# A change to a kernel

A Trainium2 kernel in raw Bass. Each change is traced through the code before it is run; then its result is given, and at the end why.

## The inputs

From the reference program:

~~~python
kernel_name = 'mk_adaln_d2_jaxref_r4_f7faf7'
~~~

The reference program's inputs, by name, type and shape:

~~~text
L0_attn_x: float32 [8, 512, 256]
L0_attn_Wqkv: float32 [768, 256]
L0_attn_Wproj: float32 [256, 256]
L0_attn_bproj: float32 [256]
L0_ffn_centroids: float32 [8, 256]
L0_ffn_ln_g: float32 [8, 256]
L0_ffn_ln_b: float32 [8, 256]
L0_ffn_w1: float32 [8, 1024, 256]
L0_ffn_b1: float32 [8, 1024]
L0_ffn_w2: float32 [8, 256, 1024]
L0_ffn_b2: float32 [8, 256]
L0_c: float32 [8, 256]
L0_wmod: float32 [256, 1536]
L1_attn_Wq: float32 [256, 256]
L1_attn_Wk: float32 [256, 256]
L1_attn_Wv: float32 [256, 256]
L1_attn_Wfc: float32 [256, 256]
L1_ffn_Wg: float32 [256, 8]
L1_ffn_W1: float32 [8, 256, 512]
L1_ffn_W2: float32 [8, 512, 256]
L1_c: float32 [8, 256]
L1_wmod: float32 [256, 1536]
~~~

## The kernel

This version passes the check below. Parts that the changes do not touch are left out, as marked.

~~~python
from contextlib import ExitStack
import numpy as np
import concourse.bass as bass
from concourse import mybir
ALU = mybir.AluOpType
ACT = mybir.ActivationFunctionType
AX = mybir.AxisListType
F32 = mybir.dt.float32
I32 = mybir.dt.int32
U32 = mybir.dt.uint32
P = 128
B, S, D = 8, 512, 256
T = B * S
NT = T // P
TB = S // P
C = D // P
H, HD = 16, 16
E = 8
F0, F1 = 1024, 512
NTILE = NT + E - 1
# ... lines 21 to 24 left out
SA, CA, GA, SB_, CB, GB = range(6)
def constants():
    p = np.arange(P)
    ident = np.eye(P)
    before = (p[:, None] < p[None, :])
    ones = np.ones((P, P))
    blocks = (p[:, None] // HD == p[None, :] // HD)
    iota_e = np.tile(np.arange(E) - E, (P, 1))
    restart = np.tile((np.arange(E * NT) % NT != 0), (P, 1))
# ... lines 34 to 38 left out
N_CONST = 4 * P + E + E * NT + NTILE + 1
def two_layer_kernel(nc, a, dbg=None):
    ctx = ExitStack()
    with ctx:
# ... lines 43 to 46 left out
        x = sbuf("x", NT * D)
        rows = sbuf("rows", NT * D)
        wlo = sbuf("wlo", 16384)
# ... lines 50 to 52 left out
        key = sbuf("key", NT * E)
        slot_i = sbuf("slot_i", NT, I32)
        weight = sbuf("weight", NT)
# ... lines 56 to 63 left out
        psall = ctx.enter_context(nc.psum_tensor("psall", [P, 8 * 512], F32))
# ... lines 65 to 67 left out
        key3 = key[:, :].rearrange("p (t e) -> p t e", e=E)
        modT4 = modT[:, :].rearrange("p (l j b) -> p l j b", l=2, b=B)
        vs4 = vs[:, :].rearrange("p (k c n) -> p k c n", k=TB, c=C)
        ident, before, ones, blocks = (cst[:, i * P:(i + 1) * P] for i in range(4))
        iota_e = cst[:, 4 * P:4 * P + E]
        restart = cst[:, 4 * P + E:4 * P + E + E * NT]
# ... lines 74 to 84 left out
        mod_d = nc.dram_tensor("mod_rows", [B, 2 * 6 * D], F32).ap()
        slots_in = nc.dram_tensor("slots_in", [NTILE * P, D], F32).ap()
        slots_out = nc.dram_tensor("slots_out", [NTILE * P, D], F32).ap()
        s_x, s_cst, s_w1, s_w2, s_wa, s_modbc = (sem(n) for n in ("s_x", "s_cst", "s_w1", "s_w2", "s_wa", "s_modbc"))
        s_zero, s_scat, s_l1w, s_bias = (sem(n) for n in ("s_zero", "s_scat", "s_l1w", "s_bias"))
# ... lines 90 to 106 left out
        def settle(eng):
            eng.nop(nofuse=True)
# ... lines 109 to 112 left out
        cv = Carve(whi)
# ... lines 114 to 122 left out
        with nc.Block() as block:
            @block.sync
            def _(eng):
# ... lines 126 to 131 left out
                eng.dma_start(wlo[:, :], a["w1"]).then_inc(s_w1, 16)
# ... lines 133 to 137 left out
            def _(eng):
                eng.wait_ge(s_c, 32)
                eng.activation(sgm, cT, ACT.Exp, scale=-1.0).then_inc(s_e, 1)
# ... lines 141 to 182 left out
        def stats(eng, ch, tiles):
            settle(eng)
# ... lines 185 to 187 left out
            settle(eng)
# ... lines 189 to 198 left out
        cv = Carve(whi)
# ... lines 200 to 204 left out
        hT = cv(C * S).rearrange("p (c n) -> p c n", c=C)
# ... lines 206 to 211 left out
        oT = fk.rearrange("p (c n) -> p c n", c=C)
        rr = vs[:, 0:0]
        tg = nb3
        kvm = [key[:, 0:0]] * 2
# ... lines 216 to 223 left out
        names = ("mv std n nT hT q kv eq ek phiq phik kvo kvm att oT pr xa mv2 std2 h hTT hT2 aff affc gp mv3 std3 n2")
        ev = {n: sem("a_" + n) for n in names.split()}
        with nc.Block() as block:
# ... lines 227 to 236 left out
            def _(eng):
# ... lines 238 to 242 left out
                with eng.Fori(0, B) as b:
                    ch.loop(b, 30)
                    xt = [x3[:, bass.ds(b * TB + k, 1), :].rearrange("p o d -> p (o d)") for k in range(TB)]
# ... lines 246 to 269 left out
                    for c in range(C):
                        last = eng.tensor_tensor(oT[:, c, :], ps[c][:, :], nb[:, c * S:(c + 1) * S], ALU.mult)
                    last.then_inc(ev["oT"], 1)
                    eng.wait_ge(ev["oT"], b + 1)
# ... lines 274 to 278 left out
                    def mb(j):
                        return modbc[:, bass.ds(b, 1), j, :].broadcast_to([P, TB, D])
                    xb = x3[:, bass.ds(b * TB, TB), :]
                    ch.do(eng.tensor_tensor(nb3, nb3, mb(0), ALU.mult))
                    ch.do(eng.tensor_tensor(xb, xb, nb3, ALU.add))
                    stats(eng, ch, xt).then_inc(ev["mv2"], 1)
# ... lines 285 to 292 left out
                    ch.put(normalize(eng, ch, [rows3[:, bass.ds(b * TB + k, 1), :].rearrange("p o d -> p (o d)")
                                               for k in range(TB)], nbk))
                    eng.wait_ge(ev["aff"], b + 1)
                    settle(eng)
                    ch.put(eng.tensor_copy(key3[:, bass.ds(b * TB, TB), :].rearrange("p k e -> p (k e)"), ps[2][:, 0:TB * E]))
# ... lines 298 to 304 left out
            def _(eng):
                with eng.Fori(0, B) as b:
                    def mT(part, c):
                        return modT4[:, 0, 2 * part + c, bass.ds(b, 1)]
# ... lines 309 to 311 left out
                    settle(eng)
                    for c in range(C):
                        last = eng.activation(hT[:, c, :], ps[c][:, :], ACT.Identity, scale=mT(CA, c), bias=mT(SA, c))
                    last.then_inc(ev["hT"], 1)
                    eng.wait_ge(ev["q"], b + 1)
                    for c in range(C):
                        last = eng.activation(fq3[:, c, :], ps[2 + c][:, :], ACT.Exp)
                    last.then_inc(ev["eq"], 1)
                    for k in range(TB):
                        eng.wait_ge(ev["kv"], b * TB + (k + 1))
                        eng.activation(vs4[:, k, :, 0:P], ps[4 + k][:, D:2 * D].rearrange("p (c n) -> p c n", c=C), ACT.Copy)
                        eng.activation(fk3[:, k, :], ps[4 + k][:, 0:D], ACT.Exp).then_inc(ev["ek"], 1)
                    eng.wait_ge(ev["mv2"], b + 1)
# ... lines 325 to 328 left out
                    for c in range(C):
                        last = eng.activation(hT[:, c, :], ps[c][:, :], ACT.Copy)
                    last.then_inc(ev["hT2"], 1)
            @block.tensor
            def _(eng):
                eng.wait_ge(s_cst, 16)
                eng.wait_ge(s_wa, 64)
                with eng.Fori(0, B) as b:
# ... lines 337 to 341 left out
                    eng.wait_ge(ev["hT"], b + 1)
                    for j in range(C):
                        for c in range(C):
                            last = eng.matmul(ps[2 + j][:, :], wqkv[:, c, j * P:(j + 1) * P], hT[:, c, :], start=c == 0, stop=c == C - 1)
                    last.then_inc(ev["q"], 1)
                    for k in range(TB):
                        for c in range(C):
                            last = eng.matmul(ps[4 + k][:, :], hT[:, c, k * P:(k + 1) * P], wqkv[:, c, D:3 * D], start=c == 0, stop=c == C - 1)
# ... lines 350 to 361 left out
                    eng.wait_ge(ev["oT"], b + 1)
                    for k in range(TB):
                        for c in range(C):
                            last = eng.matmul(ps[6 + k // 2][:, (k % 2) * D:(k % 2 + 1) * D], oT[:, c, k * P:(k + 1) * P], wproj[:, c, :],
# ... lines 366 to 373 left out
                    for k in range(TB):
                        for c in range(C):
                            last = eng.matmul(ps[2][:, k * E:(k + 1) * E], hT[:, c, k * P:(k + 1) * P], cent[:, c, :], start=c == 0, stop=c == C - 1)
                    last.then_inc(ev["aff"], 1)
        cv = Carve(whi)
        onehot, eqx, rank, tt, incl, tmp = (cv(NT * E) for _ in range(6))
        gtx, thr_b, sel = (cv(NT * E) for _ in range(3))
        mx, amin, anyt = cv(NT), cv(NT), cv(NT)
# ... lines 382 to 390 left out
        def prefix_pe(eng, src):
            eng.matmul(ps[0][:, 0:NT * E], before, src, start=True, stop=True)
            return eng.matmul(ps[1][:, 0:NT * E], ones, src, start=True, stop=True)
        def prefix_dve(eng, ch):
            ch.do(eng.tensor_copy(tt.rearrange("p (e t) -> p e t", e=E), ps[1][:, 0:NT * E].rearrange("p (t e) -> p e t", e=E)))
            ch.do(eng.tensor_tensor_scan(incl, restart, tt, 0.0, ALU.mult, ALU.add))
            ch.do(eng.tensor_tensor(tt, incl, tt, ALU.subtract))
            ch.do(eng.tensor_tensor(te(rank), te(ps[0][:, 0:NT * E]), et_as_te(tt), ALU.add))
        def choose(eng, ch):
            ch.do(eng.tensor_reduce(mx, key3, AX.X, ALU.max))
            ch.do(eng.tensor_tensor(te(eqx), key3, bc_last(mx, E), ALU.is_ge))
            ch.do(eng.tensor_tensor(te(eqx), te(eqx), bc_mid(iota_e, NT), ALU.mult))
            ch.do(eng.tensor_reduce(amin, te(eqx), AX.X, ALU.min))
            return eng.tensor_tensor(te(onehot), bc_mid(iota_e, NT), bc_last(amin, E), ALU.is_equal)
        def place(eng, ch):
            prefix_dve(eng, ch)
            total = incl.rearrange("p (e t) -> p e t", e=E)[:, :, NT - 1]
# ... lines 408 to 413 left out
            ch.do(eng.tensor_tensor(te(rank), te(rank), bc_mid(tiles_f, NT), ALU.add))
# ... lines 415 to 421 left out
        def scatter_rows(eng, first):
            for t in range(NT):
                eng.indirect_dma_start(slots_in, bass.IndirectOffsetOnAxis(slot_i[:, t:t + 1].bitcast(U32), 0), rows3[:, t, :], None,
                                       bounds_check=NTILE * P - 1, oob_is_err=False).then_inc(s_scat, 16)
            eng.wait_ge(s_scat, 16 * (first + NT))
        p_one, p_pre, p_mx, p_exp, p_plan = (sem(n) for n in ("p_one", "p_pre", "p_mx", "p_exp", "p_plan"))
        with nc.Block() as block:
# ... lines 429 to 439 left out
            def _(eng):
                eng.wait_ge(p_one, 1)
                eng.activation(weight[:, :], mx, ACT.Exp, scale=-1.0).then_inc(p_exp, 1)
# ... lines 443 to 450 left out
        class Tile:
            def __init__(self, i, at):
                self.j, self.par, self.pairs = i * 2 + at, at % 2, i + at // 2
                self.static = isinstance(i, int)
            def after(self, n):
                return not self.static or self.j >= n
        def pipeline(eng, stages, head, count=NTILE):
# ... lines 458 to 461 left out
            for at in range(head):
                step(0, at)
            pairs = (count - head) // 2
            with eng.Fori(0, pairs) as i:
                for k in range(2):
                    step(i, head + k)
            for at in range(head + 2 * pairs, count + max(lag for lag, _ in stages)):
                step(0, at)
        def expert_stage(tag, cv, w_up, w_down, nf, prep_in, hidden_act, finish, waits):
# ... lines 471 to 482 left out
            head = 6
            def expert_of(eng, t):
                return eng.value_load(tile_expert[0:1, bass.ds(t.j, 1)], min_val=0, max_val=E - 1)
            with nc.Block() as block:
                @block.sync
                def _(eng):
                    waits(eng, "sync")
                    def load(t):
                        if t.after(2):
                            eng.wait_ge(e_["tin"], t.j - 1)
                        eng.dma_start(xin[t.par], in_d[bass.ds(t.j, 1)].rearrange("o p d -> p (o d)")).then_inc(s_in[t.par], 16)
                    pipeline(eng, [(0, load)], head)
                @block.gpsimd
                def _(eng):
                    def store(t):
                        eng.wait_ge(e_["out"], t.j + 1)
                        eng.dma_start(out_d[bass.ds(t.j, 1)].rearrange("o p d -> p (o d)"), fout[t.par]).then_inc(s_st[t.par], 16)
                    pipeline(eng, [(3, store)], head)
                    for par in range(2):
                        eng.wait_ge(s_st[par], 16 * ((NTILE + 1 - par) // 2))
                @block.tensor
                def _(eng):
                    waits(eng, "tensor")
                    def turn_in(t):
                        eng.wait_ge(s_in[t.par], (t.pairs + 1) * 16)
                        if t.after(1):
                            eng.wait_ge(e_["inT"], t.j)
                        for c in range(C):
                            last = eng.transpose(b_in[:, c * P:(c + 1) * P], xin[t.par][:, c * P:(c + 1) * P], ident)
                        last.then_inc(e_["tin"], 1)
                    def up(t):
                        e = expert_of(eng, t)
                        eng.wait_ge(e_["inT"], t.j + 1)
                        if t.after(1):
                            eng.wait_ge(e_["hid"], t.j)
                        for n in range(nbank):
                            for c in range(C):
                                last = eng.matmul(b_up[n][:, :], inT[t.par][:, c * P:(c + 1) * P],
                                                  w_up[:, bass.ds(e, 1), c, n * 512:(n + 1) * 512].rearrange("p o n -> p (o n)"),
                                                  start=c == 0, stop=c == C - 1)
                        last.then_inc(e_["up"], 1)
                    def turn(t):
                        eng.wait_ge(e_["hid"], t.j + 1)
                        if t.after(1):
                            eng.wait_ge(e_["act"], t.j)
                        for f in range(nf):
                            last = eng.transpose(b_tr[f // 4][:, (f % 4) * P:(f % 4 + 1) * P], hid[t.par][:, f * P:(f + 1) * P], ident)
                        last.then_inc(e_["tr"], 1)
                    def down(t):
                        e = expert_of(eng, t)
                        eng.wait_ge(e_["act"], t.j + 1)
                        if t.after(2):
                            eng.wait_ge(e_["out"], t.j - 1)
                        for f in range(nf):
                            last = eng.matmul(b_dn[t.par][:, 0:D], hidT[t.par][:, f * P:(f + 1) * P],
                                              w_down[:, bass.ds(e, 1), f, :].rearrange("p o n -> p (o n)"),
                                              start=f == 0, stop=f == nf - 1)
                        last.then_inc(e_["dn"], 1)
                    pipeline(eng, [(0, turn_in), (1, up), (2, turn), (3, down)], head)
                @block.scalar
                def _(eng):
                    waits(eng, "scalar")
                    def act_in(t):
                        e = expert_of(eng, t)
                        eng.wait_ge(e_["tin"], t.j + 1)
                        if t.after(2):
                            eng.wait_ge(e_["up"], t.j - 1)
                        settle(eng)
                        prep_in(eng, e, inT[t.par], b_in).then_inc(e_["inT"], 1)
                    def act_hidden(t):
                        e = expert_of(eng, t)
                        eng.wait_ge(e_["tr"], t.j + 1)
                        if t.after(2):
                            eng.wait_ge(e_["dn"], t.j - 1)
                        settle(eng)
                        hidden_act(eng, e, hidT[t.par], b_tr).then_inc(e_["act"], 1)
                    pipeline(eng, [(0, act_in), (2, act_hidden)], head)
                @block.vector
                def _(eng):
                    waits(eng, "vector")
                    def copy_hidden(t):
                        eng.wait_ge(e_["up"], t.j + 1)
                        if t.after(2):
                            eng.wait_ge(e_["tr"], t.j - 1)
                        for n in range(nbank):
                            last = eng.tensor_copy(hid[t.par][:, n * 512:(n + 1) * 512], b_up[n][:, :])
                        last.then_inc(e_["hid"], 1)
                    def out_rows(t):
                        e = expert_of(eng, t)
                        eng.wait_ge(e_["dn"], t.j + 1)
                        if t.after(2):
                            eng.wait_ge(s_st[t.par], t.pairs * 16)
                        finish(eng, e, fout[t.par], b_dn[t.par]).then_inc(e_["out"], 1)
                    pipeline(eng, [(1, copy_hidden), (3, out_rows)], head)
        cv = Carve(rows)
        g0T = cv(C * E).rearrange("p (c e) -> p c e", c=C)
        be0T = cv(C * E).rearrange("p (c e) -> p c e", c=C)
        b1T = cv(F0 // P * E).rearrange("p (f e) -> p f e", e=E)
        b2bc = cv(E * D).rearrange("p (e d) -> p e d", e=E)
        def waits0(eng, who):
            if who == "sync":
                eng.dma_start(whi[:, :], a["w2"]).then_inc(s_w2, 16)
                eng.dma_start(g0T, a["ln_gT"]).then_inc(s_bias, 16)
                eng.dma_start(be0T, a["ln_bT"]).then_inc(s_bias, 16)
                eng.dma_start(b1T, a["b1T"]).then_inc(s_bias, 16)
                eng.dma_start(b2bc, a["b2"].unsqueeze(0).broadcast_to([P, E, D])).then_inc(s_bias, 16)
            else:
                eng.wait_ge(s_bias, 64)
                if who == "tensor":
                    eng.wait_ge(s_w1, 16)
                    eng.wait_ge(s_w2, 16)
        def prep0(eng, e, dst, bank):
            for c in range(C):
                last = eng.activation(dst[:, c * P:(c + 1) * P], bank[:, c * P:(c + 1) * P], ACT.Identity,
                                      scale=g0T[:, c, bass.ds(e, 1)], bias=be0T[:, c, bass.ds(e, 1)])
            return last
        def relu0(eng, e, dst, banks):
            for f in range(F0 // P):
                last = eng.activation(dst[:, f * P:(f + 1) * P], banks[f // 4][:, (f % 4) * P:(f % 4 + 1) * P], ACT.Relu,
                                      bias=b1T[:, f, bass.ds(e, 1)])
            return last
        def finish0(eng, e, dst, bank):
            return eng.tensor_tensor(dst, bank[:, 0:D], b2bc[:, bass.ds(e, 1), :].rearrange("p o d -> p (o d)"), ALU.add)
        expert_stage("f0", cv, wlo[:, :].rearrange("p (e c n) -> p e c n", e=E, c=C),
                     whi[:, :].rearrange("p (e f n) -> p e f n", e=E, n=D), F0 // P, prep0, relu0, finish0, waits0)
        GR = P // 8
        cv = Carve(whi)
        modbc = cv(B * 4 * D).rearrange("p (b j d) -> p b j d", b=B, d=D)
        wqkv1 = cv(C * 3 * D).rearrange("p (c n) -> p c n", c=C)
        wfc = cv(C * D).rearrange("p (c n) -> p c n", c=C)
        wg = cv(C * E).rearrange("p (c e) -> p c e", c=C)
# ... lines 614 to 627 stand in the diff
        ln1, ln2 = ((small[:, o:o + 6], small[:, o + 6:o + 8], small[:, o + 8:o + 9]) for o in (0, 16))
        mx1, rs1 = small[:, 32:48], small[:, 48:64]
        b_s = psall[:, 0:4 * 512].rearrange("p (g n) -> p g n", g=GR)
        b_qk, b_turn, b_o, b_v = ps[4], ps[5], ps[6], ps[7]
        b_pv = b_o[:, 0:GR * (HD + 1)].rearrange("p (g n) -> p g n", g=GR)
# ... lines 633 to 639 stand in the diff
                self.t, self.par, self.pairs, self.b = i * 4 + at, at % 2, i * 2 + at // 2, i + at // 4
                self.static = isinstance(i, int)
            def after(self, n):
                return not self.static or self.t >= n
            def wait(self, eng, s, ahead):
                if self.after(-ahead):
# ... lines 646 to 652 stand in the diff
                        stage(Token(i, at - lag))
            for at in range(head):
                step(0, at)
            with eng.Fori(0, (NT - head) // 4) as i:
                for k in range(4):
                    step(i, head + k)
            for at in range(NT, NT + max(lag for lag, _ in stages)):
                step(0, at)
        names = "f mv1 rs1 n nT hT qkv qke qo ss comp msk sub ex et pv oc tO oT pr mv2 rs2 h h1r tH h1T lg key gi"
        c_ = {n: sem("c_" + n) for n in names.split()}
        s_gat = [sem(f"s_gat{i}") for i in range(2)]
        s_qst, s_qld, s_vld, s_ost, s_old = (sem(n) for n in ("s_qst", "s_qld", "s_vld", "s_ost", "s_old"))
        s_vone, s_ebz = sem("s_vone"), sem("s_ebz")
        with nc.Block() as block:
            @block.sync
            def _(eng):
                eng.dma_start(wqkv1, a["wqkv1"]).then_inc(s_wa, 16)
                eng.dma_start(wfc, a["wfc"]).then_inc(s_wa, 16)
# ... lines 671 to 693 stand in the diff
                    eng.dma_start(o_d[t.par].rearrange("(g t) (h d) -> (t h) g d", g=GR, d=HD), oc).then_inc(s_ost, 16)
                    eng.wait_ge(s_ost, t.t * 16 + 16)
# ... lines 696 to 702 stand in the diff
                eng.memset(vp[1][:, :, HD:HD + 1], 1.0).then_inc(s_vone, 1)
                eng.memset(ebd[0], 0.0)
                eng.memset(ebd[1], 0.0).then_inc(s_ebz, 1)
                eng.wait_ge(s_wa, 128)
                def gather(t):
                    if t.after(2):
                        eng.wait_ge(c_["f"], t.t - 1)
                    eng.tensor_copy(idx[t.par][:, :], slot_i[:, bass.ds(t.t, 1)]).then_inc(c_["gi"], 1)
                    eng.wait_ge(c_["gi"], t.t + 1)
                    settle(eng)
                    eng.indirect_dma_start(fin[t.par], None, slots_out, bass.IndirectOffsetOnAxis(idx[t.par][:, :].bitcast(U32), 0),
# ... lines 714 to 722 stand in the diff
                eng.wait_ge(s_modbc, 128)
                s_d = {n: sem("cd_" + n) for n in "t1 x1 b1 t2 x2 b2 n2a n2b mx rc".split()}
                def then(t, name, ins):
                    ins.then_inc(s_d[name], 1)
                    eng.wait_ge(s_d[name], t.t + 1)
                def xt(t):
                    return x3[:, bass.ds(t.t, 1), :].rearrange("p o d -> p (o d)")
                def mb(t, j):
                    return modbc[:, bass.ds(t.b, 1), j, :].rearrange("p o d -> p (o d)")
                def moments(t, ln, names, done):
                    settle(eng)
                    then(t, names, eng.bn_stats(ln[0], xt(t)))
                    settle(eng)
                    eng.bn_aggr(ln[1], ln[0]).then_inc(c_[done], 1)
                def add_experts(t):
                    eng.wait_ge(s_gat[t.par], t.pairs * 16 + 16)
                    then(t, "t1", eng.scalar_tensor_tensor(tmp1, fin[t.par], weight[:, bass.ds(t.t, 1)], mb(t, 0), ALU.mult, ALU.mult))
                    eng.tensor_tensor(xt(t), xt(t), tmp1, ALU.add).then_inc(c_["f"], 1)
                    eng.wait_ge(c_["f"], t.t + 1)
                    moments(t, ln1, "b1", "mv1")
                def add_attention(t):
                    eng.wait_ge(c_["pr"], t.t + 1)
                    then(t, "t2", eng.tensor_tensor(tmp2, b_pr, mb(t, 1), ALU.mult))
                    then(t, "x2", eng.tensor_tensor(xt(t), xt(t), tmp2, ALU.add))
                    moments(t, ln2, "b2", "mv2")
                def norm1(t):
                    eng.wait_ge(c_["rs1"], t.t + 1)
                    if t.after(1):
                        eng.wait_ge(c_["nT"], t.t)
                    eng.tensor_scalar(n1, xt(t), ln1[1][:, 0:1], ln1[2], ALU.subtract, ALU.mult).then_inc(c_["n"], 1)
                def norm2(t):
                    eng.wait_ge(c_["rs2"], t.t + 1)
                    if t.after(1):
                        eng.wait_ge(c_["h1r"], t.t)
                        eng.wait_ge(c_["tH"], t.t)
                    then(t, "n2a", eng.tensor_scalar(h1s, xt(t), ln2[1][:, 0:1], ln2[2], ALU.subtract, ALU.mult))
                    then(t, "n2b", eng.tensor_tensor(h1s, h1s, mb(t, 2), ALU.mult))
                    eng.tensor_tensor(h1s, h1s, mb(t, 3), ALU.add).then_inc(c_["h"], 1)
                def keep_logits(t):
                    eng.wait_ge(c_["lg"], t.t + 1)
# ... lines 763 to 769 stand in the diff
                def turn_exp(t):
                    eng.wait_ge(c_["ex"], t.t + 1)
                    if t.after(2):
                        eng.wait_ge(c_["pv"], t.t - 1)
                    else:
# ... lines 775 to 781 stand in the diff
                    if t.after(1):
# ... lines 783 to 790 stand in the diff
                eng.preload_act_table_set("natural_log_exp_and_others")
                def rstd_of(t, n, ln, mv_name, done):
                    eng.wait_ge(c_[mv_name], t.t + 1)
                    eng.activation(ln[2], ln[1][:, 1:2], ACT.Ln, bias=eps_t[:, :]).then_inc(s_l[n], 1)
                    eng.wait_ge(s_l[n], t.t + 1)
                    eng.activation(ln[2], ln[2], ACT.Exp, scale=-0.5).then_inc(c_[done], 1)
                def rstd1(t):
                    rstd_of(t, 0, ln1, "mv1", "rs1")
                def rstd2(t):
                    rstd_of(t, 1, ln2, "mv2", "rs2")
                def shift_h(t):
                    eng.wait_ge(c_["nT"], t.t + 1)
                    if t.after(1):
                        eng.wait_ge(c_["qkv"], t.t)
                    settle(eng)
                    for c in range(C):
                        last = eng.activation(hTk[:, c * P:(c + 1) * P], b_turn[:, c * P:(c + 1) * P], ACT.Identity,
                                              scale=modT4[:, 1, 2 * CA + c, bass.ds(t.b, 1)], bias=modT4[:, 1, 2 * SA + c, bass.ds(t.b, 1)])
                    last.then_inc(c_["hT"], 1)
                def copy_oT(t):
                    eng.wait_ge(c_["tO"], t.t + 1)
                    if t.after(1):
                        eng.wait_ge(c_["pr"], t.t)
# ... lines 814 to 830 stand in the diff
                        eng.wait_ge(s_qst, t.t * 32)
                    eng.activation(qkT, b_qk[:, :], ACT.Copy)
                    eng.activation(vrow, b_v[:, 0:D], ACT.Copy).then_inc(c_["qke"], 1)
                def keep_h(t):
                    eng.wait_ge(c_["h"], t.t + 1)
                    settle(eng)
                    eng.activation(rows3[:, bass.ds(t.t, 1), :].rearrange("p o d -> p (o d)"), h1s, ACT.Copy).then_inc(c_["h1r"], 1)
                    eng.wait_ge(c_["tH"], t.t + 1)
                    if t.after(1):
                        eng.wait_ge(c_["lg"], t.t)
# ... lines 841 to 848 stand in the diff
                def scores(t):
                    eng.wait_ge(c_["qo"], t.t + 1)
# ... lines 851 to 863 stand in the diff
                def turn_o(t):
                    eng.wait_ge(s_old, t.t * 16 + 16)
                    t.wait(eng, c_["h1T"], -2)
                    for c in range(C):
                        last = eng.transpose(b_turn[:, D + c * P:D + (c + 1) * P], orow[:, c * P:(c + 1) * P], ident)
                    last.then_inc(c_["tO"], 1)
                def qkv(t):
# ... lines 871 to 877 stand in the diff
                    for c in range(C):
                        last = eng.matmul(b_v[:, 0:D], hTk[:, c * P:(c + 1) * P], wqkv1[:, c, 2 * D:3 * D], start=c == 0, stop=c == C - 1)
# ... lines 880 to 886 stand in the diff
                def weigh(t):
                    eng.wait_ge(c_["et"], t.t + 1)
                    eng.wait_ge(s_vld, t.t * 16 + 16)
                    if t.after(1):
                        eng.wait_ge(c_["oc"], t.t)
                    t.wait(eng, c_["key"], -4)
                    for g in range(GR):
                        last = eng.matmul(b_pv[:, g, :], ebd[t.par][:, g, :], vp[t.par][:, g, :], start=True, stop=True)
# ... lines 895 to 901 stand in the diff
                def logits(t):
                    eng.wait_ge(c_["h1T"], t.t + 1)
                    t.wait(eng, c_["oc"], 3)
# ... lines 905 to 917 stand in the diff
                ch = Chain(eng, "s_vq")
                ch.do(eng.tensor_reduce(mx, key3, AX.X, ALU.max))
                eng.tensor_tensor(key3, key3, bc_last(mx, E), ALU.subtract).then_inc(q_sub, 1)
                eng.wait_ge(q_exp, 1)
                ch.do(eng.tensor_reduce(mx, key3, AX.X, ALU.add))
                ch.do(eng.reciprocal(mx, mx))
                ch.do(eng.tensor_tensor(key3, key3, bc_last(mx, E), ALU.mult))
                ch.put(eng.memset(thr, 0))
                ch.put(eng.memset(bit, 1 << (PROB_BITS - 1)))
                ch.sync()
                with eng.Fori(0, PROB_BITS) as i:
                    ch.loop(i, 5)
                    ch.do(eng.tensor_tensor(cand, thr, bit, ALU.bitwise_or))
                    ch.do(eng.tensor_tensor(te(tmp), key3, bc_mid(cand_f, NT), ALU.is_ge))
                    eng.tensor_reduce(part, te(tmp).rearrange("p t e -> p e t"), AX.X, ALU.add).then_inc(q_part, 1)
                    eng.wait_ge(q_cnt, i + 1)
                    ch.do(eng.scalar_tensor_tensor(add_i, ps[0][:, 0:E], float(CAP), bit, ALU.is_ge, ALU.mult))
                    ch.put(eng.tensor_tensor(thr, thr, add_i, ALU.bitwise_or))
                    ch.put(eng.tensor_scalar(bit, bit, 1, None, ALU.logical_shift_right))
                    ch.sync()
                    ch.end(PROB_BITS)
                ch.do(eng.tensor_tensor(te(gtx), key3, bc_mid(thr_f, NT), ALU.is_gt))
                eng.tensor_reduce(part, te(gtx).rearrange("p t e -> p e t"), AX.X, ALU.add).then_inc(q_gt, 1)
                eng.tensor_tensor(te(sel), key3, bc_mid(thr_f, NT), ALU.is_equal).then_inc(q_eq, 1)
                eng.wait_ge(q_pe, 1)
                ch.do(eng.tensor_scalar(ngt, ps[2][:, 0:E], -1.0, float(CAP), ALU.mult, ALU.add))
                prefix_dve(eng, ch)
                ch.do(eng.tensor_tensor(te(rank), te(rank), bc_mid(ngt, NT), ALU.is_lt))
                eng.wait_ge(q_eq, 1)
                ch.do(eng.tensor_tensor(sel, sel, rank, ALU.mult))
                ch.do(eng.tensor_tensor(sel, sel, gtx, ALU.add))
                ch.do(eng.tensor_reduce(anyt, te(sel), AX.X, ALU.max))
                ch.do(eng.tensor_tensor(tmp, key[:, :], sel, ALU.mult))
                ch.do(eng.scalar_tensor_tensor(tmp, sel, -1.0, tmp, ALU.add, ALU.add))
                ch.do(eng.tensor_tensor(te(tmp), te(tmp), bc_last(anyt, E), ALU.mult))
                ch.do(eng.tensor_scalar(anyt, anyt, -1.0, 1.0, ALU.mult, ALU.add))
                ch.do(eng.tensor_tensor(key3, key3, bc_last(anyt, E), ALU.mult))
                ch.do(eng.tensor_tensor(key[:, :], key[:, :], tmp, ALU.add))
                choose(eng, ch).then_inc(q_one, 1)
                ch.put(eng.tensor_copy(weight[:, :], mx))
                eng.wait_ge(q_pre, 1)
                place(eng, ch)
                eng.memset(small[:, 0:1], 0.0).then_inc(q_plan, 1)
            @block.scalar
            def _(eng):
                eng.wait_ge(q_sub, 1)
                eng.activation(key[:, :], key[:, :], ACT.Exp).then_inc(q_exp, 1)
            @block.tensor
            def _(eng):
                with eng.Fori(0, PROB_BITS) as i:
                    eng.wait_ge(q_part, i + 1)
                    eng.matmul(ps[0][:, 0:E], ones, part, start=True, stop=True).then_inc(q_cnt, 1)
                eng.wait_ge(q_gt, 1)
                eng.matmul(ps[2][:, 0:E], ones, part, start=True, stop=True)
                eng.wait_ge(q_eq, 1)
                prefix_pe(eng, sel).then_inc(q_pe, 1)
                eng.wait_ge(q_one, 1)
                prefix_pe(eng, onehot).then_inc(q_pre, 1)
            @block.gpsimd
            def _(eng):
                eng.wait_ge(q_plan, 1)
                scatter_rows(eng, NT)
        def waits1(eng, who):
            if who == "tensor":
                eng.wait_ge(s_l1w, 32)
        def prep1(eng, e, dst, bank):
            return eng.activation(dst, bank[:, 0:D], ACT.Copy)
        def gelu1(eng, e, dst, banks):
            return eng.activation(dst, banks[0][:, :], ACT.Gelu)
        def finish1(eng, e, dst, bank):
            return eng.tensor_copy(dst, bank[:, 0:D])
        expert_stage("f1", Carve(rows), wlo[:, 0:8192].rearrange("p (e c n) -> p e c n", e=E, c=C),
                     wlo[:, 8192:16384].rearrange("p (e f n) -> p e f n", e=E, n=D), F1 // P, prep1, gelu1, finish1, waits1)
        cv = Carve(whi)
        gb1 = cv(B * D).rearrange("p (b d) -> p b d", b=B)
        fr = [cv(D) for _ in range(TB)]
        z_gb, z_gi, z_f, z_out = (sem("z_" + n) for n in "gb gi f out".split())
        z_gat = [sem(f"z_gat{k}") for k in range(TB)]
        with nc.Block() as block:
            @block.sync
            def _(eng):
                eng.dma_start(gb1, mod_rows4[:, 1, GB, :].unsqueeze(0).broadcast_to([P, B, D])).then_inc(z_gb, 16)
                out_b = a["out"].rearrange("(b k p) d -> b p k d", k=TB, p=P)
                with eng.Fori(0, B) as b:
                    eng.wait_ge(z_f, b * TB + (TB + 1))
                    eng.dma_start(out_b[bass.ds(b, 1)].rearrange("o p k d -> p (o k) d"), x3[:, bass.ds(b * TB, TB), :]).then_inc(z_out, 16)
                eng.wait_ge(z_out, 16 * B)
            @block.gpsimd
            def _(eng):
                with eng.Fori(0, B) as b:
                    for k in range(TB):
                        eng.wait_ge(z_f, b * TB + 1)
                        eng.tensor_copy(idx[k % 2][:, :], slot_i[:, bass.ds(b * TB + k, 1)]).then_inc(z_gi, 1)
                        eng.wait_ge(z_gi, b * TB + (k + 1))
                        settle(eng)
                        eng.indirect_dma_start(fr[k], None, slots_out, bass.IndirectOffsetOnAxis(idx[k % 2][:, :].bitcast(U32), 0),
# ... lines 1014 to 1017 left out
            def _(eng):
# ... lines 1019 to 1021 left out
                with eng.Fori(0, B) as b:
                    ch.loop(b, TB)
                    for k in range(TB):
                        xk = x3[:, bass.ds(b * TB + k, 1), :].rearrange("p o d -> p (o d)")
                        eng.wait_ge(z_gat[k], b * 16 + 16)
                        ch.do(eng.scalar_tensor_tensor(fr[k], fr[k], weight[:, bass.ds(b * TB + k, 1)],
                                                       gb1[:, bass.ds(b, 1), :].rearrange("p o d -> p (o d)"), ALU.mult, ALU.mult))
                        eng.tensor_tensor(xk, xk, fr[k], ALU.add).then_inc(z_f, 1)
                    ch.end(B)
def kernel(L0_attn_x, L0_attn_Wqkv, L0_attn_Wproj, L0_attn_bproj, L0_ffn_centroids, L0_ffn_ln_g, L0_ffn_ln_b,
# ... lines 1032 to 1041 left out
    arrays = {
# ... lines 1043 to 1058 left out
        "W1": k_major(L1_ffn_W1).reshape(P, -1),
# ... lines 1060 to 1065 left out
    for name, arr in arrays.items():
        arr = np.ascontiguousarray(arr)
        feed["in_" + name] = arr
        aps[name] = nc.dram_tensor("in_" + name, arr.shape, mybir.dt.from_np(arr.dtype), kind="ExternalInput").ap()
    aps["out"] = nc.dram_tensor("out", [T, D], F32, kind="ExternalOutput").ap()
# ... lines 1071 to 1073 left out
~~~

## The check

Each version is built for the chip and then run in the instruction-level simulator with its race detector on. The run must end, and the outputs must be finite and agree with the reference within bounds. A version can fail by a data race, a semaphore race, a deadlock, NaN or inf, wrong values, a read of memory that it has not written, or a refusal by the build. The simulator fills memory that was never written with NaN and refuses most reads of bytes that still belong to an earlier tile. The race detector takes semaphore waits and drains, with what follows from them, as order. Queue order serves between TensorE's matmuls and transposes, except in the row-tile case below; on another engine it does not order a compute instruction's write after an earlier compute instruction's read, whatever the distance. It also counts as data races, when nothing orders them, two engines on one PSUM bank and 32-partition quadrant, reads included; two matmuls from different row tiles of one tiling mode into one bank and quadrant; and two Pool instructions in which different Q7 cores both read or both write the same 16 partitions, the cores being counted from each operand's start partition. A wait on an engine's compute instruction covers its earlier compute instructions. Most reads of SBUF or PSUM bytes last written under another tensor's name are refused, padding included.

## Change 1, to the kernel above

~~~diff
--- before.py
+++ after.py
@@ -614,14 +614,13 @@
         mask = cv(32)
         ebd = [cv(GR * P).rearrange("p (g n) -> p g n", g=GR) for _ in range(2)]
         hTk, oTk, n1 = cv(D), cv(D), cv(D)
-        sc = cv(GR * 32)
         qkT = cv(4 * P)
         cw = Carve(wlo)
-        cw(8192)
-        qk16 = cw(4 * 8 * P).rearrange("p (n t) -> p n t", n=4 * 8)
-        qg = cw(H * P).rearrange("p (t h) -> p t h", t=P)
+        qk16 = [cw(4 * 8 * P).rearrange("p (n t) -> p n t", n=4 * 8) for _ in range(2)]
+        qg = [cw(H * P).rearrange("p (t h) -> p t h", t=P) for _ in range(2)]
         h1s, h1T, tmp1, tmp2 = cw(D), cw(D), cw(D), cw(D)
         vp = [cw(GR * (HD + 1)).rearrange("p (g n) -> p g n", g=GR) for _ in range(2)]
+        sc = [cw(GR * 32).rearrange("p (g n) -> p g n", n=32) for _ in range(2)]
         fin = [vs[:, 0:D], vs[:, D:2 * D]]
         vrow, orow = vs[:, 2 * D:3 * D], vs[:, 3 * D:4 * D]
         oc = extra[:, 0:D].rearrange("p (g d) -> p g d", g=GR)
@@ -633,7 +632,7 @@
         b_lg = b_o[:, 480:480 + E]
         b_pr = b_v[:, D:2 * D]
         qk_d = [nc.dram_tensor(f"qk_turn{i}", [4 * P, P], F32).ap() for i in range(2)]
-        v_d = [nc.dram_tensor(f"v_turn{i}", [P, D], F32).ap() for i in range(2)]
+        v_d = nc.dram_tensor("v_turn", [NT, P, D], F32).ap()
         o_d = [nc.dram_tensor(f"o_turn{i}", [P, D], F32).ap() for i in range(2)]
         class Token:
             def __init__(self, i, at):
@@ -646,7 +645,7 @@
                     count = self.t + (ahead + 1)
                     eng.wait_ge(s, min(count, NT) if self.static else count)
         def token_pipeline(eng, stages):
-            head = 8
+            head = 12
             def step(i, at):
                 for lag, stage in stages:
                     if not isinstance(i, int) or 0 <= at - lag < NT:
@@ -671,23 +670,22 @@
                 eng.dma_start(wg, a["wg"]).then_inc(s_wa, 16)
                 eng.dma_start(mask, a["mask"]).then_inc(s_wa, 16)
                 load_modbc(eng, [(0, GB), (1, GA), (1, CB), (1, SB_)])
-                eng.dma_start(wlo[:, 0:8192], a["W1"]).then_inc(s_l1w, 16)
                 def turn_qkv(t):
                     eng.wait_ge(c_["qke"], t.t + 1)
                     eng.dma_start(qk_d[t.par].rearrange("(c p) t -> p c t", p=P), qkT.rearrange("p (c t) -> p c t", c=4)).then_inc(s_qst, 16)
-                    if t.after(2):
-                        eng.wait_ge(s_vld, t.t * 16 - 16)
-                    eng.dma_start(v_d[t.par], vrow).then_inc(s_qst, 16)
+                    settle(eng)
+                    eng.dma_start(v_d[bass.ds(t.t, 1)].rearrange("o p d -> (o p) d"), vrow).then_inc(s_qst, 16)
                     eng.wait_ge(s_qst, t.t * 32 + 32)
-                    if t.after(1):
-                        eng.wait_ge(c_["ss"], t.t)
-                    eng.dma_start(qk16[0:HD], qk_d[t.par].rearrange("(n d) t -> d n t", d=HD)).then_inc(s_qld, 16)
+                    settle(eng)
+                    t.wait(eng, c_["ss"], -2)
+                    eng.dma_start(qk16[t.par][0:HD], qk_d[t.par].rearrange("(n d) t -> d n t", d=HD)).then_inc(s_qld, 16)
                 def load_v(t):
                     if t.after(2):
                         eng.wait_ge(c_["pv"], t.t - 1)
                     else:
                         eng.wait_ge(s_vone, 1)
-                    eng.dma_start(vp[t.par][:, :, 0:HD], v_d[t.par].rearrange("(g t) (h d) -> (t h) g d", g=GR, d=HD)
+                    settle(eng)
+                    eng.dma_start(vp[t.par][:, :, 0:HD], v_d[bass.ds(t.t, 1)].rearrange("o (g t) (h d) -> (o t h) g d", g=GR, d=HD)
                                   ).then_inc(s_vld, 16)
                 def turn_o(t):
                     eng.wait_ge(c_["oc"], t.t + 1)
@@ -696,7 +694,7 @@
                     if t.after(1):
                         eng.wait_ge(c_["tO"], t.t)
                     eng.dma_start(orow, o_d[t.par]).then_inc(s_old, 16)
-                token_pipeline(eng, [(1, turn_qkv), (2, load_v), (4, turn_o)])
+                token_pipeline(eng, [(2, turn_qkv), (6, load_v), (7, turn_o)])
             @block.gpsimd
             def _(eng):
                 eng.memset(vp[0][:, :, HD:HD + 1], 1.0)
@@ -714,9 +712,9 @@
                                            bounds_check=NTILE * P - 1, oob_is_err=False).then_inc(s_gat[t.par], 16)
                 def mask_scores(t):
                     eng.wait_ge(c_["comp"], t.t + 1)
-                    s3 = sc.rearrange("p (g n) -> p g n", n=32)
+                    s3 = sc[t.par]
                     eng.tensor_tensor(s3, s3, bc_mid(mask, GR), ALU.add).then_inc(c_["msk"], 1)
-                token_pipeline(eng, [(0, gather), (3, mask_scores)])
+                token_pipeline(eng, [(5, mask_scores), (0, gather)])
             @block.vector
             def _(eng):
                 ch = {}
@@ -763,7 +761,7 @@
                     settle(eng)
                     eng.tensor_copy(key3[:, bass.ds(t.t, 1), :].rearrange("p o e -> p (o e)"), b_lg).then_inc(c_["key"], 1)
                 def sub_max(t):
-                    s3 = sc.rearrange("p (g n) -> p g n", n=32)
+                    s3 = sc[t.par]
                     eng.wait_ge(c_["msk"], t.t + 1)
                     then(t, "mx", eng.tensor_reduce(mx1, s3, AX.X, ALU.max))
                     eng.tensor_tensor(s3, s3, bc_last(mx1, 32), ALU.subtract).then_inc(c_["sub"], 1)
@@ -775,7 +773,7 @@
                         eng.wait_ge(s_ebz, 1)
                     for q in range(4):
                         rows_q = slice(32 * q, 32 * q + 32)
-                        last = eng.transpose(ebd[t.par][rows_q, :, 32 * q:32 * q + 32], sc[rows_q, :].rearrange("p (g n) -> p g n", n=32))
+                        last = eng.transpose(ebd[t.par][rows_q, :, 32 * q:32 * q + 32], sc[t.par][rows_q])
                     last.then_inc(c_["et"], 1)
                 def divide(t):
                     eng.wait_ge(c_["pv"], t.t + 1)
@@ -783,8 +781,8 @@
                         eng.wait_ge(s_ost, t.t * 16)
                     then(t, "rc", eng.reciprocal(rs1, b_pv[:, :, HD]))
                     eng.tensor_tensor(oc, b_pv[:, :, 0:HD], bc_last(rs1, HD), ALU.mult).then_inc(c_["oc"], 1)
-                token_pipeline(eng, [(8, keep_logits), (1, add_experts), (7, add_attention), (1, norm1), (7, norm2),
-                                     (3, sub_max), (4, divide), (3, turn_exp)])
+                token_pipeline(eng, [(2, norm1), (10, norm2), (9, add_attention), (6, turn_exp), (5, sub_max), (1, add_experts),
+                                     (7, divide), (10, keep_logits)])
             @block.scalar
             def _(eng):
                 s_l = [sem("ca_l1"), sem("ca_l2")]
@@ -814,17 +812,15 @@
                     eng.activation(oTk, b_turn[:, D:2 * D], ACT.Copy).then_inc(c_["oT"], 1)
                 def compact(t):
                     eng.wait_ge(c_["ss"], t.t + 1)
-                    if t.after(1):
-                        eng.wait_ge(c_["et"], t.t)
+                    t.wait(eng, c_["et"], -2)
                     for q in range(4):
                         rows_q = slice(32 * q, 32 * q + 32)
-                        last = eng.activation(sc[rows_q, :].rearrange("p (g n) -> p g n", n=32), b_s[rows_q, :, 32 * q:32 * q + 32], ACT.Copy)
+                        last = eng.activation(sc[t.par][rows_q], b_s[rows_q, :, 32 * q:32 * q + 32], ACT.Copy)
                     last.then_inc(c_["comp"], 1)
                 def order_q(t):
                     eng.wait_ge(s_qld, t.t * 16 + 16)
-                    if t.after(1):
-                        eng.wait_ge(c_["ss"], t.t)
-                    eng.activation(qg[0:HD], qk16[0:HD, 0:H, :].rearrange("p h t -> p t h"), ACT.Copy).then_inc(c_["qo"], 1)
+                    t.wait(eng, c_["ss"], -2)
+                    eng.activation(qg[t.par][0:HD], qk16[t.par][0:HD, 0:H, :].rearrange("p h t -> p t h"), ACT.Copy).then_inc(c_["qo"], 1)
                 def keep_qkv(t):
                     eng.wait_ge(c_["qkv"], t.t + 1)
                     if t.after(1):
@@ -841,8 +837,9 @@
                     eng.activation(h1T, b_turn[:, 0:D], ACT.Copy).then_inc(c_["h1T"], 1)
                 def exps(t):
                     eng.wait_ge(c_["sub"], t.t + 1)
-                    eng.activation(sc, sc, ACT.Exp, scale=HD ** -0.5).then_inc(c_["ex"], 1)
-                token_pipeline(eng, [(3, compact), (6, copy_oT), (1, rstd1), (1, shift_h), (7, rstd2), (1, keep_qkv), (7, keep_h), (2, order_q), (3, exps)])
+                    eng.activation(sc[t.par], sc[t.par], ACT.Exp, scale=HD ** -0.5).then_inc(c_["ex"], 1)
+                token_pipeline(eng, [(5, compact), (2, shift_h), (10, keep_h), (2, keep_qkv), (8, copy_oT), (3, order_q),
+                                     (1, rstd1), (9, rstd2), (5, exps)])
             @block.tensor
             def _(eng):
                 eng.wait_ge(s_wa, 128)
@@ -851,13 +848,13 @@
                     if t.after(1):
                         eng.wait_ge(c_["comp"], t.t)
                     for g in range(GR):
-                        q = qg[0:HD, 8 * g:8 * g + 8, :].rearrange("p t h -> p (t h)")
-                        k = qk16[0:HD, H:2 * H, 8 * g:8 * g + 8].rearrange("p h t -> p t h")
+                        q = qg[t.par][0:HD, 8 * g:8 * g + 8, :].rearrange("p t h -> p (t h)")
+                        k = qk16[t.par][0:HD, H:2 * H, 8 * g:8 * g + 8].rearrange("p h t -> p t h")
                         last = eng.matmul(b_s[:, g, :], q, k, start=True, stop=True)
                     last.then_inc(c_["ss"], 1)
                 def turn_n(t):
                     eng.wait_ge(c_["n"], t.t + 1)
-                    t.wait(eng, c_["oT"], -5)
+                    t.wait(eng, c_["oT"], -7)
                     for c in range(C):
                         last = eng.transpose(b_turn[:, c * P:(c + 1) * P], n1[:, c * P:(c + 1) * P], ident)
                     last.then_inc(c_["nT"], 1)
@@ -871,7 +868,7 @@
                     eng.wait_ge(c_["hT"], t.t + 1)
                     if t.after(1):
                         eng.wait_ge(c_["qke"], t.t)
-                    t.wait(eng, c_["mv2"], -6)
+                    t.wait(eng, c_["mv2"], -7)
                     for m in range(4):
                         for c in range(C):
                             eng.matmul(b_qk[:, m * P:(m + 1) * P], wqkv1[:, c, m * P:(m + 1) * P], hTk[:, c * P:(c + 1) * P], start=c == 0, stop=c == C - 1)
@@ -880,7 +877,7 @@
                     last.then_inc(c_["qkv"], 1)
                 def turn_h(t):
                     eng.wait_ge(c_["h"], t.t + 1)
-                    t.wait(eng, c_["hT"], 6)
+                    t.wait(eng, c_["hT"], 8)
                     for c in range(C):
                         last = eng.transpose(b_turn[:, c * P:(c + 1) * P], h1s[:, c * P:(c + 1) * P], ident)
                     last.then_inc(c_["tH"], 1)
@@ -895,7 +892,7 @@
                     last.then_inc(c_["pv"], 1)
                 def project(t):
                     eng.wait_ge(c_["oT"], t.t + 1)
-                    t.wait(eng, c_["qke"], 5)
+                    t.wait(eng, c_["qke"], 6)
                     for c in range(C):
                         last = eng.matmul(b_pr, oTk[:, c * P:(c + 1) * P], wfc[:, c, :], start=c == 0, stop=c == C - 1)
                     last.then_inc(c_["pr"], 1)
@@ -905,13 +902,14 @@
                     for c in range(C):
                         last = eng.matmul(b_lg, h1T[:, c * P:(c + 1) * P], wg[:, c, :], start=c == 0, stop=c == C - 1)
                     last.then_inc(c_["lg"], 1)
-                token_pipeline(eng, [(8, logits), (6, turn_o), (1, turn_n), (1, qkv), (4, weigh), (7, turn_h), (6, project), (2, scores)])
+                token_pipeline(eng, [(2, turn_n), (9, project), (7, weigh), (10, turn_h), (2, qkv), (8, turn_o), (10, logits), (4, scores)])
         q_sub, q_exp, q_part, q_cnt, q_gt, q_ng, q_eq, q_pe, q_one, q_pre, q_plan = (
             sem("q_" + n) for n in "sub exp part cnt gt ng eq pe one pre plan".split())
         thr_f, cand_f = thr.bitcast(F32), cand.bitcast(F32)
         with nc.Block() as block:
             @block.sync
             def _(eng):
+                eng.dma_start(wlo[:, 0:8192], a["W1"]).then_inc(s_l1w, 16)
                 eng.dma_start(wlo[:, 8192:16384], a["W2"]).then_inc(s_l1w, 16)
             @block.vector
             def _(eng):
~~~

### Trace

1. The hunks in order.
 - Carves: `qk16` and `qg` become pairs in `wlo` from offset 0. `sc` becomes a pair in `wlo`.
 - `v_d` becomes one DRAM tensor with a row block per token. `head` goes from 8 to 12.
 - Sync: the W1 load leaves this block. `turn_qkv` loses its `s_vld` wait, and its `c_["ss"]` wait goes from one token back to two. `load_v` indexes `v_d` by token. Lags become 2, 6, 7.
 - Pool: `mask_scores` uses `sc[t.par]`; lags 5, 0.
 - Vector, scalar and tensor: paired buffers, new lags and list orders, and new constants -7, 8, 6 in the cross waits.
 - Next block: the W1 load goes there, on `s_l1w`.

2. Space in `wlo`, in fp32 columns: 2*4096 + 2*2048 + 4*256 + 2*16*17 + 2*512 = 8192 + 4096 + 1024 + 544 + 1024 = 14880, under 16384. `whi` only shrinks. W1 lands in columns 0 to 8191 after this block ends, and `waits1` still waits for `s_l1w` at 32, the sum of both loads. Closed.

3. Pipeline trips. NT is 32 and head is 12, so the loop makes (32-12)/4 = 5 trips of four steps, and the drain starts at step 32. Token parity `at % 2` survives because a trip moves by 4. The largest lag is 10, below head, so no token in the loop is negative. Closed.

4. Does bank 5 (`b_turn`) keep its turns? At step s the tensor list runs turn_n(s-2), turn_h(s-10), turn_o(s-8).
 - turn_n(t) waits for oT of t-7. Scalar step t+1 holds keep_h(t-9) and then copy_oT(t-7), so that wait covers both reads.
 - turn_h(t) waits for hT of t+8, which is the turn_n of its own step; project(t+1) earlier in that step waited for oT of t+1.
 - turn_o(t) waits for h1T of t-2, the turn_h of its step.
 Closed, in the drain too.

5. Bank 7 (`b_v`, `b_pr`): project(t) waits for qke of t+6, the last `b_v` read before step t+9. qkv(t+7) in the same step waits for mv2 of t. Bank 6: logits(t) waits for oc of t+3, the weigh of its step, and weigh(t) waits for key of t-4, the logits of the step before. Both close.

6. Is there a cycle? At step s, scalar's first stage compact(s-5) needs scores from step s-1. Pool's mask(s-5) needs that compact. Vector's sub_max needs the mask, and its earlier stages need rs1 and rs2 from step s-1 and pr from tensor's second stage. weigh(s-7) needs et and vld from step s-1. Sync's turn_qkv(s-2) needs qke from step s and `ss` of s-4, which is tensor's last stage in step s. That scores needs comp of s-5, from scalar's first stage in step s, and qo of s-4, from step s-1. No stage depends on a later one, so no deadlock appears.

7. Paired buffers. The load into `qk16[t.par]` waits for ss of t-2, whose scores read that buffer. order_q waits for the same before writing `qg[t.par]`. compact waits for et of t-2 before writing `sc[t.par]`. For `qk_d[t.par]`, the store of t follows qke of t. That comes after order_q(t-2) on scalar, whose wait on `s_qld` should mean the load of t-2 is finished. This rests on `s_qld` being sound, which the next step tests.

8. `s_qld` is one semaphore for a stream of loads. The load increments it with `.then_inc(s_qld, 16)`, and the reader does `eng.wait_ge(s_qld, t.t * 16 + 16)`. Can two loads be in flight together? The Trainium skill's DMA page says that a DMA's increments come from up to 16 engines finishing independently, and that two DMAs in flight on one semaphore can meet the earlier one's wait with increments of the later one.
 Before the change, load t waited for ss of t-1. That needs qo of t-1, which needs the `s_qld` wait for load t-1, so one load was in flight at most.
 Now load t waits for ss of t-2 and qke of t.

9. By hand for tokens 0 and 1.
 - Sync step 2 issues load 0. Sync step 3 runs `turn_qkv(1)`: it waits for qke at 2 and `s_qst` at 64. The `ss` wait with -2 is skipped because `after(2)` is false for static t=1. Then load 1 is issued.
 - Scalar step 3 runs compact (no token), shift_h(1), keep_qkv(1), then order_q(0), which waits for `s_qld` at 16. qke of 1 is raised before that wait.
 So nothing orders load 1's issue after load 0's completion. The waits on `s_qst` concern the stores only. Load 0 may have given 12 increments and load 1 four, and order_q(0) passes at 16 with `qk16[0]` partly unwritten.

10. Middle trip, t=15: load 15 waits for ss of 13 and qke of 15. Scalar has then passed order_q(13) in step 16, and order_q(14) stands after keep_qkv(15) in step 17. Tensor's qkv(15) is in step 17, before scores(13). Nothing there awaits load 14. The same overlap holds up to token 31, so the finding does not rest on the head.

11. `s_vld`, where the diff removes `eng.wait_ge(s_vld, t.t * 16 - 16)`. While turn_qkv runs, sync step t+6 waits for qke of t+4. Tensor's qkv(t+4) comes after weigh(t-1), which waited for vld of t-1, so load_v(t) follows load_v(t-1). In the drain turn_qkv is gone after step 33. load_v(28) in step 34 waits only for pv of 26, plus turn_o(26)'s conditions, and vld of 27 is awaited by weigh(27) in step 34. Loads 27 and 28 can be in flight together on `s_vld`, the same fault again.

12. `v_d` itself: each token has its own rows, and sync waits for `s_qst` at t*32+32 before load_v(t). The two stores share `s_qst`, but that wait is for their full sum. Closed.

13. Weighing: banks, capacity and progress hold. The shared `s_qld` lets a wait be met by increments of two DMAs from token 1 on, whatever the schedule; the `s_vld` overlap comes late. The data race on `qk16` is a consequence of the same wait. The expected report is a semaphore race on `s_qld`.

Verdict before the run: it fails with a semaphore race (chance of passing: 7 in 100).

### Result

The version failed with a data race.

~~~text
PsumBankConflict: PSUM bank conflict (core 0): PE WRITE(psall) and the earlier DVE READ(psall) both use PSUM bank 7, partitions 0-31, and nothing orders them: the earlier instruction is DVE instruction #1344 and engine PE is only synchronized with DVE instructions through #1343.
Prior Instruction I-4723 : DVE TensorTensor wait:S[c_pr]>=31 out=[dt.float32@wlo_set+13056:[[16384, 128], [1, 256]]] in=[dt.float32@psall_set+3840:[[4096, 128], [1, 256]], dt.float32@whi_set+7424:[[16384, 128], [1, 256]]] op=AluOpType.mult  update:S[cd_t2]++1
Current Instruction I-6640 :  PE Matmult wait:S[c_qke]>=32 out=[dt.float32@psall_set+3840:[[4096, 128], [1, 256]]] in=[dt.float32@whi_set+9728:[[16384, 128], [1, 256]], dt.float32@whi_set+14640:[[16384, 128], [1, 128]]] start_tensor_calc=True stop_tensor_calc=False tile_size=(128, 128) tile_position=(0, 0) 
~~~

## Trying a fix

PE's current instruction writes psall column 3840 = 7*512 + 256, which is `b_pr`: `project`. The prior DVE #1344, waiting for `c_pr` at 31, is `add_attention(30)`'s multiply by `mb(t, 1)`, so the writer is `project(31)`. PE knows DVE only through #1343, the end of `norm2(29)`, learned through `turn_h(29)`. Step 5 treats bank 7's `b_v` reads and the mv2 wait in `qkv`, but `qkv(31)` runs in step 33. Later `project(t)` leans on `logits(t-2)`, whose wait for oc of t+1 covers `add_attention(t-1)` in the new vector order. For t=31 that count is clamped to 32: `divide(31)` is in vector step 38, `add_attention(30)` in step 39. Lags 9 and 7 with the clamp open this gap. A repair must order `project(t)` after that read; waiting in `project` itself serves every token, the drain included.

~~~diff
--- before.py
+++ after.py
@@ -894,4 +894,5 @@
                     eng.wait_ge(c_["oT"], t.t + 1)
                     t.wait(eng, c_["qke"], 6)
+                    t.wait(eng, c_["mv2"], -1)
                     for c in range(C):
                         last = eng.matmul(b_pr, oTk[:, c * P:(c + 1) * P], wfc[:, c, :], start=c == 0, stop=c == C - 1)
~~~

`project(31)` now waits for mv2 at 31, raised after `add_attention(30)` has read `b_pr`. No cycle arises: that stage needs pr of 30 from the preceding tensor step. The remaining bank 5 and 6 turns in steps 40 and 41 follow oT, h1T and h. The overlaps that steps 8 to 11 suppose on `s_qld` and `s_vld` were not reported; intervening stores awaited on the same queue probably order those increments. They, and the following blocks, are the remaining risk. Chance of passing: 82 in 100.

The patched version passed the check.

The pass confirms that the mv2 wait in `project` cures the report, and the supposed semaphore overlaps again went unreported; the patched version was not run on a chip. For tokens before 31 the wait repeats order that `qkv` or `logits` already gives, so it adds order at token 31 alone.

## Why change 1 failed

The rule comes from the check: two engines on one PSUM bank and quadrant need an ordering wait, reads included. Before the change, `(7, turn_h)` stood ahead of `(6, project)`, so each `project` followed a wait for the previous token's `h`, made after its `add_attention`. The new list reverses them. On a chip, the Trainium skill's PSUM page says, two such accesses at the same time raise an error, and the reader mostly gets wrong data. Here both also name the same 256 columns, so `project(31)` could overwrite values that `add_attention(30)` has not yet read.

The trace in hindsight. Step 5's "Both close" is false for bank 7; the waits that it lists there hold, and bank 6 does close. The step never asked who orders `project` after the previous token's `add_attention`, nor ran bank 7 through the drain. Step 1 passed over the reversed hunk as "list orders".

Steps 9 to 11 rightly find that, for `s_qld` and in the drain for `s_vld`, no wait of the reader comes before the next load, but they stop there. An increment that a wait did not count is also safe when it follows the increments that were counted. Sync issues stores after load t-1 and waits for them on `s_qst` before load t; in the drain, turn_o(26)'s store on `s_ost` stands between load_v(27) and load_v(28). By the Trainium skill's DMA page, an increment lands only after every earlier write from its SDMA engine, and a store of 128 partitions runs on all 16 engines, so these waits likely supply that order. Step 9's "The waits on `s_qst` concern the stores only", step 10's "Nothing there awaits load 14" and step 11's "the same fault again" are then wrong. No run reported a semaphore race, and the patched version keeps both overlaps. Step 13 wrongly expected that race and wrongly said that the banks hold.

To carry over. When a pipeline's lags and stage order change, list for each PSUM bank and quadrant the accesses of every engine, reads included, and find the wait that orders each before the next access from another engine. Repeat for the last token, where stages have ended and clamped counts no longer reach ahead.
